# Moving the bulk load of x onto the semaphore of the x1 output stores, with the waits that count it

A Trainium2 kernel in raw Bass, reviewed for correctness before it was run.

## The reference

~~~python
import numpy as np
import jax
import jax.numpy as jnp
def _softmax(x, axis=-1):
    return jax.nn.softmax(x, axis=axis)
def _gelu(x):
    return jax.nn.gelu(x, approximate=True)
def _silu(x):
    return jax.nn.silu(x)
def _sigmoid(x):
    return jax.nn.sigmoid(x)
def _layernorm(x, axis=-1, eps=1e-05):
    m = jnp.mean(x, axis=axis, keepdims=True)
    v = jnp.var(x, axis=axis, keepdims=True)
    return (x - m) / jnp.sqrt(v + eps)
def _scatter_add(tgt, idx, src, axis=0):
    return tgt.at[idx].add(src)
def _segment_sum(src, seg, n):
    return jax.ops.segment_sum(src, seg, n)
kernel_name = 'mk_flamingo_gated_d1_seqx_r8_84c938'
def setup_inputs(seed: int=0):
    np.random.seed(seed)
    _w = jnp.asarray
    def _rec_inputs():
        import jax
        import jax.numpy as jnp
        _rk = jax.random.key(seed)
        x = -0.0002928 + 1 * jax.random.normal(jax.random.fold_in(_rk, 1), (32, 128, 128), jnp.float32)
        _lenS = 128 - jax.random.randint(jax.random.fold_in(_rk, 7), (32,), 0, max(1, 128 // 4) + 1, jnp.int32)
        _lenS2 = 128 - jax.random.randint(jax.random.fold_in(_rk, 8), (32,), 0, max(1, 128 // 4) + 1, jnp.int32)
        _ctx_1024P = jax.random.normal(jax.random.fold_in(_rk, 11), (32, 16, 128), jnp.float32)
        _ctx_1024c = jax.random.dirichlet(jax.random.fold_in(_rk, 511), 0.3 * jnp.ones((16,), jnp.float32), (32, 128))
        _ctx_1024t = jnp.einsum('bsk,bkd->bsd', _ctx_1024c, _ctx_1024P)
        _ctx_1024t = _ctx_1024t * jax.lax.rsqrt(jnp.mean(jnp.square(_ctx_1024t)) + 1e-12) * 0.953939
        ctx_1024 = -1.39393e-06 + 0.999914 * (_ctx_1024t + 0.3 * jax.random.normal(jax.random.fold_in(_rk, 611), (32, 128, 128), jnp.float32))
        _g = jax.random.normal(jax.random.fold_in(_rk, 9001), (2, 1), jnp.float32)
        _g = jnp.sign(_g) * jnp.maximum(jnp.abs(_g), 1.0) + (_g == 0) * 1.0
        g_xattn = _g[0]
        g_ffn = _g[1]
        return (x, ctx_1024, g_xattn, g_ffn)
    x, ctx_1024, g_xattn, g_ffn = _rec_inputs()
    def _L0_xattn_setup():
        import jax, jax.numpy as jnp
        import numpy as np
        DIM = 128
        HEADS = 16
        HEAD_DIM = DIM // HEADS
        SCALE = HEAD_DIM ** (-0.5)
        B, N, S = (2, 256, 256)
        def _slice_head(x, W_qkv, b_qkv, idx):
            b, l, _ = x.shape
            qkv = (x @ W_qkv + b_qkv).reshape(b, l, 3, HEADS, HEAD_DIM)
            return jnp.transpose(qkv[:, :, idx], (0, 2, 1, 3))
        key = jax.random.key(seed)
        ks = jax.random.split(key, 5)
        return {'query': jax.random.normal(ks[0], (B, N, DIM), dtype=jnp.float32), 'key': jax.random.normal(ks[1], (B, S, DIM), dtype=jnp.float32), 'value': jax.random.normal(ks[2], (B, S, DIM), dtype=jnp.float32), 'W_qkv': jax.random.normal(ks[3], (DIM, 3 * DIM), dtype=jnp.float32) * DIM ** (-0.5), 'b_qkv': jnp.zeros((3 * DIM,), dtype=jnp.float32), 'W_out': jax.random.normal(ks[4], (DIM, DIM), dtype=jnp.float32) * DIM ** (-0.5), 'b_out': jnp.zeros((DIM,), dtype=jnp.float32)}
    _L0_xattn_all = _L0_xattn_setup()
    _L0_xattn_in = {k: v for k, v in _L0_xattn_all.items() if k in ('W_qkv', 'b_qkv', 'W_out', 'b_out')}
    del _L0_xattn_all
    def _L0_ffn_setup():
        import jax, jax.numpy as jnp
        import numpy as np
        def _moe_forward(x, Wg, W1, b1, W2, b2):
            B, S, H = x.shape
            E = Wg.shape[1]
            tokens = x.reshape(-1, H)
            T = tokens.shape[0]
            C = -(-T // E)
            logits = tokens @ Wg
            gates = jax.nn.softmax(logits, axis=-1)
            idx = jnp.argmax(gates, axis=1)
            mask1 = jax.nn.one_hot(idx, E, dtype=gates.dtype)
            locations1 = jnp.cumsum(mask1, axis=0) - 1.0
            mask1 = mask1 * (locations1 < C).astype(gates.dtype)
            loc_s = jnp.sum(locations1 * mask1, axis=1).astype(jnp.int32)
            gates1 = jnp.sum(gates * mask1, axis=1)
            loc_oh = jax.nn.one_hot(loc_s, C, dtype=gates.dtype)
            dispatch = mask1[:, :, None] * loc_oh[:, None, :]
            combine = gates1[:, None, None] * dispatch
            expert_in = jnp.einsum('tec,th->ech', dispatch, tokens)
            hidden = jax.nn.relu(jnp.einsum('ech,ehf->ecf', expert_in, W1) + b1[:, None, :])
            expert_out = jnp.einsum('ecf,efh->ech', hidden, W2) + b2[:, None, :]
            out = jnp.einsum('tec,ech->th', combine, expert_out)
            return out.reshape(B, S, H)
        key = jax.random.key(seed)
        ks = jax.random.split(key, 6)
        B, S, H, F, E = (4, 256, 128, 512, 8)
        x = jax.random.normal(ks[0], (B, S, H), dtype=jnp.float32)
        Wg = jax.random.normal(ks[1], (H, E), dtype=jnp.float32) * (1.0 / np.sqrt(H))
        W1 = jax.random.normal(ks[2], (E, H, F), dtype=jnp.float32) * (1.0 / np.sqrt(H))
        b1 = jnp.zeros((E, F), dtype=jnp.float32)
        W2 = jax.random.normal(ks[3], (E, F, H), dtype=jnp.float32) * (1.0 / np.sqrt(F))
        b2 = jnp.zeros((E, H), dtype=jnp.float32)
        return {'x': x, 'Wg': Wg, 'W1': W1, 'b1': b1, 'W2': W2, 'b2': b2}
    _L0_ffn_all = _L0_ffn_setup()
    _L0_ffn_in = {k: v for k, v in _L0_ffn_all.items() if k in ('Wg', 'W1', 'b1', 'W2', 'b2')}
    del _L0_ffn_all
    return {'x': x, 'ctx_1024': ctx_1024, 'g_xattn': g_xattn, 'g_ffn': g_ffn, 'L0_xattn_W_qkv': _L0_xattn_in['W_qkv'], 'L0_xattn_b_qkv': _L0_xattn_in['b_qkv'], 'L0_xattn_W_out': _L0_xattn_in['W_out'], 'L0_xattn_b_out': _L0_xattn_in['b_out'], 'L0_ffn_Wg': _L0_ffn_in['Wg'], 'L0_ffn_W1': _L0_ffn_in['W1'], 'L0_ffn_b1': _L0_ffn_in['b1'], 'L0_ffn_W2': _L0_ffn_in['W2'], 'L0_ffn_b2': _L0_ffn_in['b2']}
def reference(x, ctx_1024, g_xattn, g_ffn, L0_xattn_W_qkv, L0_xattn_b_qkv, L0_xattn_W_out, L0_xattn_b_out, L0_ffn_Wg, L0_ffn_W1, L0_ffn_b1, L0_ffn_W2, L0_ffn_b2):
    import jax
    import jax.numpy as jnp
    def _L0_xattn_ref(query, key, value, W_qkv, b_qkv, W_out, b_out):
        import jax, jax.numpy as jnp
        import numpy as np
        DIM = 128
        HEADS = 16
        HEAD_DIM = DIM // HEADS
        SCALE = HEAD_DIM ** (-0.5)
        B, N, S = (2, 256, 256)
        def _slice_head(x, W_qkv, b_qkv, idx):
            b, l, _ = x.shape
            qkv = (x @ W_qkv + b_qkv).reshape(b, l, 3, HEADS, HEAD_DIM)
            return jnp.transpose(qkv[:, :, idx], (0, 2, 1, 3))
        q = _slice_head(query, W_qkv, b_qkv, 0)
        k = _slice_head(key, W_qkv, b_qkv, 1)
        v = _slice_head(value, W_qkv, b_qkv, 2)
        attn = jnp.einsum('bhnd,bhsd->bhns', q, k) * SCALE
        attn = jax.nn.softmax(attn, axis=-1)
        out = jnp.einsum('bhns,bhsd->bhnd', attn, v)
        out = jnp.transpose(out, (0, 2, 1, 3)).reshape(query.shape[0], query.shape[1], DIM)
        return out @ W_out + b_out
    def _L0_ffn_ref(x, Wg, W1, b1, W2, b2):
        import jax, jax.numpy as jnp
        import numpy as np
        def _moe_forward(x, Wg, W1, b1, W2, b2):
            B, S, H = x.shape
            E = Wg.shape[1]
            tokens = x.reshape(-1, H)
            T = tokens.shape[0]
            C = -(-T // E)
            logits = tokens @ Wg
            gates = jax.nn.softmax(logits, axis=-1)
            idx = jnp.argmax(gates, axis=1)
            mask1 = jax.nn.one_hot(idx, E, dtype=gates.dtype)
            locations1 = jnp.cumsum(mask1, axis=0) - 1.0
            mask1 = mask1 * (locations1 < C).astype(gates.dtype)
            loc_s = jnp.sum(locations1 * mask1, axis=1).astype(jnp.int32)
            gates1 = jnp.sum(gates * mask1, axis=1)
            loc_oh = jax.nn.one_hot(loc_s, C, dtype=gates.dtype)
            dispatch = mask1[:, :, None] * loc_oh[:, None, :]
            combine = gates1[:, None, None] * dispatch
            expert_in = jnp.einsum('tec,th->ech', dispatch, tokens)
            hidden = jax.nn.relu(jnp.einsum('ech,ehf->ecf', expert_in, W1) + b1[:, None, :])
            expert_out = jnp.einsum('ecf,efh->ech', hidden, W2) + b2[:, None, :]
            out = jnp.einsum('tec,ech->th', combine, expert_out)
            return out.reshape(B, S, H)
        return _moe_forward(x, Wg, W1, b1, W2, b2)
    x = x + jnp.tanh(g_xattn[0]) * _L0_xattn_ref(_layernorm(x, axis=-1), ctx_1024, ctx_1024, L0_xattn_W_qkv, L0_xattn_b_qkv, L0_xattn_W_out, L0_xattn_b_out)
    x = x + jnp.tanh(g_ffn[0]) * _L0_ffn_ref(_layernorm(x, axis=-1), L0_ffn_Wg, L0_ffn_W1, L0_ffn_b1, L0_ffn_W2, L0_ffn_b2)
    return x
_drawn_inputs = setup_inputs
def setup_inputs(seed=0):
    import zlib
    import numpy as np
    out = dict(_drawn_inputs(seed))
    spreads = {'L0_xattn_b_qkv': (0.0, 0.1),
     'L0_xattn_b_out': (0.0, 0.1),
     'L0_ffn_b1': (0.0, 0.36),
     'L0_ffn_b2': (0.0, 0.1)}
    factors = {}
    for name, (base, spread) in spreads.items():
        noise = np.random.default_rng([zlib.crc32(name.encode()), seed]).standard_normal(out[name].shape)
        drawn = base * np.exp(spread * noise) if base else spread * noise
        out[name] = jnp.asarray(drawn.astype(out[name].dtype))
    for name, factor in factors.items():
        out[name] = (out[name] * factor).astype(out[name].dtype)
    return out
~~~

## The kernel before

This version passed the check below.

Parts that the change does not touch are left out, as marked.

~~~python
from contextlib import ExitStack
import concourse.bass as bass
from concourse import mybir
F32 = mybir.dt.float32
BF16 = mybir.dt.bfloat16
U32 = mybir.dt.uint32
ALU = mybir.AluOpType
ACT = mybir.ActivationFunctionType
AX = mybir.AxisListType
P = 128
GB = 4
BODY = 8
EPS = 1e-5
Q_PARTS = (0, 0, 0, 1, 1, 2)
K_PARTS = (0, 1, 2, 0, 1, 0)
REC = 2 * P + 2
def flamingo_kernel(nc, x, ctx_in, g_xattn, g_ffn, w_qkv, b_qkv, w_out, b_out, wg, w1, b1, w2, b2, consts, out):
    B, L, D = x.shape
    E, _, F = w1.shape
    T = B * L
    CAP = -(-T // E)
    HEADS = 16
    HD = D // HEADS
    HV = 32
    SCALE = float(HD) ** -0.5
    NG = B // GB
    GT = GB * L
    SLOTS = len(Q_PARTS)
    KR = SLOTS * HD
    KM = KR + 2
    FC = F // P
    ET = CAP // P
    NONE = 2 * T
    LOOP0, LOOP1 = BODY, B - BODY
    FIRST, LAST = -8, 4 * (NG - 1) + 11
    assert L == P and D == P and CAP == 4 * P and F == 4 * P and E == 8
    with ExitStack() as ctx:
        def sb(name, shape, dt=F32):
            return ctx.enter_context(nc.sbuf_tensor(name, shape, dt))
        def ps(name):
            return ctx.enter_context(nc.psum_tensor(name, [P, 2, 512], F32))
        def sem(name):
            return ctx.enter_context(nc.semaphore(name))
        def sem2(name):
            return [sem(name + "0"), sem(name + "1")]
        rec_dram = nc.dram_tensor("rec_dram", (T, REC), F32).ap()
        S = ps("S")
        TS = ps("TS")
        O = ps("O")
        X = ps("X")
# ... lines 51 to 73 left out
        fence_p = sb("fence_p", [P, 1])
        x_sb = sb("x_sb", [P, B, D])
        c_sb = [sb(f"c_sb{i}", [P, GB, D]) for i in range(2)]
        cT = [sb(f"cT{i}", [P, GT]) for i in range(2)]
        xn = sb("xn", [P, GB, D])
        xnT = sb("xnT", [P, GT])
        st1 = sb("st1", [P, GB, 6])
        mv1 = sb("mv1", [P, GB, 2])
        rs1 = sb("rs1", [P, 2, GB])
        full = [sb(f"full_{s}", [P, GT]) for s in "qk"]
        rest = [sb(f"rest_{s}", [P, GT]) for s in "qk"]
        parts = [[sb(f"parts_{s}{i}", [P, 3, GT], BF16) for i in range(2)] for s in "qk"]
        qp = [sb(f"qp{i}", [P, HEADS, GT], BF16) for i in range(2)]
        kp = [sb(f"kp{i}", [P, HEADS, GT], BF16) for i in range(2)]
        vals = [sb(f"vals{i}", [P, GB, HEADS, HV]) for i in range(2)]
        ones_row = sb("ones_row", [2 * HEADS, GT], BF16)
        oraw = [sb(f"oraw{i}", [P, 4 * L]) for i in range(2)]
        negm = [sb(f"negm{i}", [P, HEADS]) for i in range(2)]
        mpart = [sb(f"mpart{i}", [P, 2, HEADS], BF16) for i in range(2)]
        mrow = [sb(f"mrow{i}", [2 * HEADS, P], BF16) for i in range(2)]
        prob = [sb(f"prob{i}", [P, HEADS * L]) for i in range(2)]
        rl = sb("rl", [P, HEADS])
        on = [sb(f"on{i}", [P, D]) for i in range(2)]
        onT = [sb(f"onT{i}", [P, L]) for i in range(2)]
        st2 = sb("st2", [P, GB, 6])
        mv2 = sb("mv2", [P, GB, 2])
        rs2 = sb("rs2", [P, 2, GB])
        rec = [sb(f"rec{i}", [P, GB, REC]) for i in range(2)]
        xn2T = sb("xn2T", [P, GT])
        lgs = sb("lgs", [P, GB, E])
        lmax = sb("lmax", [P, GB])
        ldif = sb("ldif", [P, GB, E])
        lexp = sb("lexp", [P, GB, E])
        lsum = sb("lsum", [P, GB])
        cand = sb("cand", [P, GB, E])
        choice = sb("choice", [P, GB])
        mask = sb("mask", [P, GB, E], BF16)
        seen = sb("seen", [P, E], BF16)
        seen_g = sb("seen_g", [P, E])
        at_e = sb("at_e", [P, GB, E])
        loc = sb("loc", [P, GB])
        over = sb("over", [P, GB])
        base = sb("base", [P, GB])
        slot = [sb(f"slot{i}", [P, GB], U32) for i in range(2)]
        w1s = [sb(f"w1s{i}", [P, F]) for i in range(2)]
        w2s = [sb(f"w2s{i}", [P, FC, D]) for i in range(2)]
        b1_all = sb("b1_all", [P, E, FC])
        b2_all = sb("b2_all", [P, E, D])
        b1_act = [sb(f"b1_act{i}", [P, 1, FC]) for i in range(2)]
        b1_dve = [sb(f"b1_dve{i}", [P, 1, FC]) for i in range(2)]
        xe = [sb(f"xe{i}", [P, ET, D]) for i in range(2)]
        xr = [sb(f"xr{i}", [P, ET, REC - D]) for i in range(2)]
        xeT = [sb(f"xeT{i}", [P, CAP]) for i in range(2)]
        hid = [qp[i][:, 0:8, :].rearrange("p h n -> p (h n)").bitcast(F32).rearrange("p (f n) -> p f n", f=FC)
               for i in range(2)]
        yb = sb("yb", [P, CAP])
        gate2 = [sb(f"gate2_{i}", [P, ET]) for i in range(2)]
        tok = [sb(f"tok{i}", [P, ET], U32) for i in range(2)]
        fin = [sb(f"fin{i}", [P, ET, D]) for i in range(2)]
        s_cst, s_wqkv, s_bias, s_late = sem("s_cst"), sem("s_wqkv"), sem("s_bias"), sem("s_late")
        s_zero, s_vset, s_tanh, s_pset = sem("s_zero"), sem("s_vset"), sem("s_tanh"), sem("s_pset")
        x_in = [sem(f"x_in{i}") for i in range(3)]
        c_in, q_in, k_in, m_in = sem2("c_in"), sem2("q_in"), sem2("k_in"), sem2("m_in")
        x1_out, sent = sem("x1_out"), sem2("sent")
        p_cT, p_xT, p_q, p_k, p_v = sem("p_cT"), sem("p_xT"), sem("p_q"), sem("p_k"), sem("p_v")
        g_zero = sem("g_zero")
        v_ones, g_vals = sem("v_ones"), sem("g_vals")
        p_back, a_O, s_ones = sem("p_back"), sem("a_O"), sem("s_ones")
        p_S, p_m, p_T, p_O, p_oT, p_at = sem("p_S"), sem("p_m"), sem("p_T"), sem("p_O"), sem("p_oT"), sem("p_at")
        p_nT, p_lg, p_pos = sem("p_nT"), sem("p_lg"), sem("p_pos")
        a_cT, a_xT, a_q, a_k, a_m = sem("a_cT"), sem("a_xT"), sem("a_q"), sem("a_k"), sem("a_m")
        a_exp, a_oT, a_nT, a_lexp = sem("a_exp"), sem("a_oT"), sem("a_nT"), sem("a_lexp")
        v_st1, v_mv1, v_xn, v_v, v_red, v_m1, v_m = (sem("v_st1"), sem("v_mv1"), sem("v_xn"), sem("v_v"), sem("v_red"),
                                                     sem("v_m1"), sem("v_m"))
        v_rl, v_on, v_x1, v_st2, v_mv2, g_xn2 = sem("v_rl"), sem("v_on"), sem("v_x1"), sem("v_st2"), sem("v_mv2"), sem("g_xn2")
        v_lg, v_ldif, v_route, v_mask, v_pos, v_place, v_slot = (sem("v_lg"), sem("v_ldif"), sem("v_route"), sem("v_mask"),
                                                                sem("v_pos"), sem("v_place"), sem("v_slot"))
        g_e1, g_rs1, g_e2, g_rs2, g_xb, q_split, k_split = (sem("g_e1"), sem("g_rs1"), sem("g_e2"), sem("g_rs2"), sem("g_xb"),
                                                           sem("q_split"), sem("k_split"))
        g_fence, a_qf, a_kf = sem("g_fence"), sem("a_qf"), sem("a_kf")
        q_rest, k_rest = sem("q_rest"), sem("k_rest")
        w1_in, w2_in, xe_in, xr_in, fin_out = sem2("w1_in"), sem2("w2_in"), sem2("xe_in"), sem2("xr_in"), sem2("fin_out")
        b12_in, v_b1 = sem("b12_in"), sem("v_b1")
        p_eT, p_H, p_Y = sem("p_eT"), sem("p_H"), sem("p_Y")
        a_eT, a_H, v_H, v_yb, v_gate2, v_tok, v_fin = (sem("a_eT"), sem("a_H"), sem("v_H"), sem("v_yb"), sem("v_gate2"),
                                                       sem("v_tok"), sem("v_fin"))
        x_v = x.rearrange("b p d -> p b d")
        out_v = out.rearrange("b p d -> p b d")
        out_rows = out.rearrange("b p d -> (b p) d")
        ctx_v = ctx_in.rearrange("b p d -> p b d")
        rec_v = rec_dram.rearrange("(e t p) c -> e p t c", t=ET, p=P)
        def per_batch(v, r, per=1):
            return v if r is None else r * (per * BODY) + v
        def per_group(v, r, per=1):
            return v if r is None else r * (per * BODY // GB) + v
        def is_batch(n):
            return 0 <= n < B
        def is_group(g):
            return 0 <= g < NG
        BATCH_TASKS = ("m", "at", "back", "oT")
        def x_tasks(c):
            j, g = c % GB, c // GB
            first = {1: ("v", g), 2: ("cT", g + 2), 3: ("k", g + 2)}.get(j)
            third = {2: ("lg", g - 2), 3: ("pos", g - 2)}.get(j)
            if g + 2 == 0:
                first, third = (first, ("k", 0)) if j == 2 else (None if j == 3 else first, third)
            second = {1: ("nT", g - 2), 2: ("xT", g + 2), 3: ("q", g + 2)}.get(j)
            bank0 = [("at", c - 5), ("m", c - 1), second]
            bank1 = [first, ("back", c - 4), third, ("oT", c - 4)]
            ok = lambda t: t is not None and (is_batch(t[1]) if t[0] in BATCH_TASKS else is_group(t[1]))
            return [[t for t in bank0 if ok(t)], [t for t in bank1 if ok(t)]]
        before = {}
        for bank in range(2):
            last = None
            for c in range(FIRST, LAST + 1):
                for t in x_tasks(c)[bank]:
                    before[t] = last
                    last = t
        emptied = {"v": v_v, "cT": a_cT, "k": a_kf, "lg": v_lg, "pos": v_pos, "nT": a_nT, "xT": a_xT, "q": a_qf,
# ... lines 193 to 219 left out
        def _(sp):
            sp.dma_start(x_sb[:, 0:GB, :], x_v[:, 0:GB, :]).then_inc(x_in[0], 16)
            sp.dma_start(cst[:], consts).then_inc(s_cst, 16)
            sp.dma_start(wqkv[:], w_qkv).then_inc(s_wqkv, 16)
# ... lines 224 to 231 left out
                sp.dma_start(w1s[e % 2][:], moved(w1[e % 2], at)).then_inc(w1_in[e % 2], 16)
            def load_w2(e, at):
                sp.dma_start(w2s[e % 2][:], moved(w2[e % 2].rearrange("(f p) n -> p f n", p=P), at)).then_inc(w2_in[e % 2], 16)
            scratch = sp.alloc_register("ready")
            def ready(*values):
                for v in values:
                    if not isinstance(v, int):
                        sp.reg_mov(scratch, v)
            def late_loads():
                sp.dma_start(x_sb[:, GB:2 * GB, :], x_v[:, GB:2 * GB, :]).then_inc(x_in[1], 16)
                sp.dma_start(bv[:], b_qkv[2 * D:3 * D].rearrange("(a n) -> a n", a=1).broadcast_to([P, D])).then_inc(s_late, 16)
                sp.dma_start(bout[:], b_out.rearrange("(a n) -> a n", a=1).broadcast_to([P, D])).then_inc(s_late, 16)
                sp.dma_start(wout[:], w_out).then_inc(s_late, 16)
                sp.dma_start(wg_sb[:], wg).then_inc(s_late, 16)
            pieces = [("k", s) for s in range(SLOTS)] + [("q", s) for s in range(SLOTS)]
            def pack(H, r, lo, hi):
                p = H % 2
                if lo == 0:
                    ready(per_batch(4 * (GB * H - 5) + 4, r, 4), per_group(H + 1, r))
                    if H >= 2:
                        sp.wait_ge(p_T, per_batch(4 * (GB * H - 5) + 4, r, 4))
                    sp.wait_ge(k_split, per_group(H + 1, r))
                    sp.wait_ge(a_k, per_group(H + 1, r))
                for side, s in pieces[lo:hi]:
                    if (side, s) == ("q", 0):
                        sp.wait_ge(q_split, per_group(H + 1, r))
                        sp.wait_ge(a_q, per_group(H + 1, r))
                    dst = (kp if side == "k" else qp)[p][s * HD:(s + 1) * HD, :, :]
                    src = parts[side == "k"][p][:, (K_PARTS if side == "k" else Q_PARTS)[s], :]
                    sp.dma_start(dst, src).then_inc((k_in if side == "k" else q_in)[p], 16)
            def step(c, r):
                j, g = c % GB, c // GB
                if j == 2 and is_group(g + 1):
                    pack(g + 1, r, 0, SLOTS)
                loads, stores = j == 0 and is_group(g + 2), j == 0 and is_group(g - 2)
                if j == 0:
                    ready(per_batch(c, r), per_group(g + 1, r), per_batch(GB * (g - 2) + GB, r))
                if is_batch(c - 1):
                    sp.wait_ge(a_m, per_batch(c, r))
                if is_batch(c - 1):
                    n, p = c - 1, (c - 1) % 2
                    G = n // GB
                    t0 = (n % GB) * L
                    sp.dma_start(qp[G % 2][KR:KM, :, t0:t0 + L], mrow[p][:]).then_inc(m_in[p], 16)
                if stores:
                    sp.wait_ge(v_x1, per_batch(GB * (g - 2) + GB, r))
                    sl = bass.ds(per_group((g - 2) * GB, r, GB), GB)
                    sp.dma_start(out_v[:, sl, :], rec[g % 2][:, :, D:2 * D]).then_inc(x1_out, 16)
                if loads:
                    if g + 2 >= 2:
                        sp.wait_ge(p_cT, per_group(g + 1, r))
                    sp.dma_start(c_sb[g % 2][:], ctx_v[:, bass.ds(per_group((g + 2) * GB, r, GB), GB), :]).then_inc(c_in[g % 2], 16)
                if j == 2 and is_group(g + 1):
                    pack(g + 1, r, SLOTS, 2 * SLOTS)
                if c == -8:
                    late_loads()
                if c == -7:
                    sp.dma_start(x_sb[:, 2 * GB:, :], x_v[:, 2 * GB:, :]).then_inc(x_in[2], 16)
                if c == -1:
                    sp.wait_ge(v_ones, 1)
                    for i in range(2):
                        sp.dma_start(kp[i][KR:KM, :, :], ones_row[:]).then_inc(s_ones, 16)
                if c == B + 2:
                    for e in range(2):
                        load_w1(e, None)
                        load_w2(e, None)
                    sp.dma_start(b1_all[:], b1.rearrange("e (f p) -> p e f", p=P),
                                 allow_slow_non_contiguous=True).then_inc(b12_in, 16)
                    sp.dma_start(b2_all[:], b2.rearrange("(a e) n -> a (e n)", a=1).broadcast_to([P, E * D])).then_inc(b12_in, 16)
            run_steps(step, sp)
            def load_xe(e, at):
                sp.dma_start(xe[e % 2][:], moved(rec_v[e % 2][:, :, 0:D], at)).then_inc(xe_in[e % 2], 16)
            def load_xr(e, at):
                sp.dma_start(xr[e % 2][:], moved(rec_v[e % 2][:, :, D:REC], at)).then_inc(xr_in[e % 2], 16)
            for p in range(2):
                sp.wait_ge(sent[p], 64 + 16 * GB * (NG // 2))
            for e in range(2):
                load_xe(e, None)
            for e in range(2):
                load_xr(e, None)
            sp.wait_ge(p_eT, 1)
            load_xe(2, 2 * CAP * REC)
            def loads(e, r):
                def at(v, per):
                    return v if r is None else r * (2 * per) + v
                w_at = at(e * D * F, D * F)
                xe_at, xr_at = at((e + 1) * CAP * REC, CAP * REC), at(e * CAP * REC + D, CAP * REC)
                turned, used, through = at(e, 1), at(4 * (e - 1), 4), at(e - 1, 1)
                ready(w_at * 4, xe_at * 4, xr_at * 4, turned, used, through)
                sp.wait_ge(p_H, used)
                load_w1(e, w_at)
                if e < E - 1:
                    sp.wait_ge(p_eT, turned)
                    load_xe(e + 1, xe_at)
                sp.wait_ge(p_Y, through)
                load_w2(e, w_at)
                sp.wait_ge(v_fin, through)
                load_xr(e, xr_at)
            with sp.Fori(0, (E - 4) // 2) as r:
                for e in (2, 3):
                    loads(e, r)
            for e in (E - 2, E - 1):
                loads(e, None)
            sp.wait_ge(x1_out, 16 * NG)
            for p in range(2):
                sp.wait_ge(fin_out[p], 16 * ET * (E // 2))
        @block.tensor
        def _(pe):
            def group_task(name, idx, r):
                bank_free(pe, name, idx, r)
                if name == "cT":
                    pe.wait_ge(c_in[idx % 2], per_group(16 * (idx // 2) + 16, r, 8))
                    if idx == 0:
                        pe.wait_ge(s_cst, 16)
                    for k in range(GB):
                        mm = nc.tensor.transpose(X[:, 1, k * L:(k + 1) * L], c_sb[idx % 2][:, k, :], ident)
                    mm.then_inc(p_cT, 1)
                elif name == "xT":
                    pe.wait_ge(v_xn, per_group(idx + 1, r))
                    for k in range(GB):
                        mm = nc.tensor.transpose(X[:, 0, k * L:(k + 1) * L], xn[:, k, :], ident)
                    mm.then_inc(p_xT, 1)
                elif name == "k":
                    pe.wait_ge(a_cT, per_group(idx + 1, r))
                    if idx == 0:
                        pe.wait_ge(s_vset, 1)
                    nc.tensor.matmul(X[:, 1, :], wk_dh[:], cT[idx % 2][:], start=True, stop=True).then_inc(p_k, 1)
                elif name == "q":
                    pe.wait_ge(a_xT, per_group(idx + 1, r))
                    nc.tensor.matmul(X[:, 0, :], wq_dh[:], xnT[:], start=True, stop=True).then_inc(p_q, 1)
                elif name == "v":
                    for k in range(GB):
                        mm = nc.tensor.matmul(X[:, 1, k * L:(k + 1) * L], cT[idx % 2][:, k * L:(k + 1) * L],
                                              wqkv[:, 2 * D:3 * D], start=True, stop=True)
                    mm.then_inc(p_v, 1)
                elif name == "nT":
                    pe.wait_ge(g_xn2, per_group(idx + 1, r))
                    for k in range(GB):
                        mm = nc.tensor.transpose(X[:, 0, k * L:(k + 1) * L], rec[idx % 2][:, k, 0:D], ident)
                    mm.then_inc(p_nT, 1)
                elif name == "lg":
                    pe.wait_ge(a_nT, per_group(idx + 1, r))
                    for k in range(GB):
                        mm = nc.tensor.matmul(X[:, 1, k * E:(k + 1) * E], xn2T[:, k * L:(k + 1) * L], wg_sb[:],
                                              start=True, stop=True)
                    mm.then_inc(p_lg, 1)
                elif name == "pos":
                    pe.wait_ge(v_mask, per_group(idx + 1, r))
                    for k in range(GB):
                        o = X[:, 1, k * E:(k + 1) * E]
                        nc.tensor.matmul(o, before_b[:], mask[:, k, :], start=True, stop=False)
                        for k2 in range(k):
                            nc.tensor.matmul(o, ones_b[:], mask[:, k2, :], start=False, stop=False)
                        mm = nc.tensor.matmul(o, ones_b[:], seen[:], start=False, stop=True)
                    mm.then_inc(p_pos, 1)
            def scores(n, q, r):
                G, t0 = n // GB, (n % GB) * L
                if q == 0 and n % GB == 0:
                    pe.wait_ge(q_in[G % 2], per_group(96 * (G // 2) + 96, r, 48))
                    pe.wait_ge(k_in[G % 2], per_group(96 * (G // 2) + 96, r, 48))
                if 4 * n + q >= 2:
# ... lines 393 to 507 left out
        def _(act):
# ... lines 509 to 526 left out
            def step(c, r):
# ... lines 528 to 536 left out
                if j == 2 and is_group(g + 2):
                    H = g + 2
# ... lines 539 to 557 left out
                if j == 2 and is_group(g + 2):
                    H = g + 2
# ... lines 560 to 567 left out
                if j == 1 and is_group(g - 2):
                    G = g - 2
# ... lines 570 to 579 left out
                if j == 2 and is_group(g - 2):
                    G = g - 2
# ... lines 582 to 609 left out
                for e in (2, 3):
                    expert(e, r)
            for e in (E - 2, E - 1):
                expert(e, None)
        @block.vector
        def _(dve):
            V = nc.vector
            def fence(i):
                return V.tensor_tensor(fence_v[:, i:i + 1], ident[:, 0:1], ident[:, 0:1], ALU.mult)
            def top(n, q, r):
                dve.wait_ge(p_S, per_batch(4 * n + q + 1, r, 4))
                if n >= 2 and q == 0:
                    dve.wait_ge(v_m, per_batch(n - 1, r))
                V.tensor_reduce(negm[n % 2][:, 4 * q:4 * q + 4], S[:, q % 2, :].rearrange("p (h k) -> p h k", h=4),
                                AX.X, ALU.max, negate=True).then_inc(v_red, 1)
            def split_copy(n, r):
                dve.wait_ge(v_red, per_batch(4 * n + 4, r, 4))
                if n >= 2:
                    dve.wait_ge(p_m, per_batch(n - 1, r))
                V.tensor_copy(mpart[n % 2][:, 0, :], negm[n % 2][:]).then_inc(v_m1, 1)
            def split_rest(n, r):
                dve.wait_ge(v_m1, per_batch(n + 1, r))
                V.tensor_tensor(mpart[n % 2][:, 1, :], negm[n % 2][:], mpart[n % 2][:, 0, :], ALU.subtract).then_inc(v_m, 1)
            def normalise(n, r):
                o = X[:, 1, :].rearrange("p (h v) -> p h v", v=HV)
                dve.wait_ge(p_back, per_batch(n + 1, r))
                if n >= 1:
                    dve.wait_ge(v_on, per_batch(n, r))
                V.reciprocal(rl[:], o[:, :, HD]).then_inc(v_rl, 1)
                dve.wait_ge(v_rl, per_batch(n + 1, r))
                if n >= 2:
                    dve.wait_ge(p_oT, per_batch(n - 1, r))
                V.tensor_tensor(on[n % 2][:].rearrange("p (h d) -> p h d", d=HD), o[:, :, 0:HD],
                                rl[:].unsqueeze(2).broadcast_to([P, HEADS, HD]), ALU.mult).then_inc(v_on, 1)
            def residual(n, r):
                dve.wait_ge(p_at, per_batch(n + 1, r))
                dve.wait_ge(g_xb, per_group(n // GB + 1, r))
                G, row1 = n // GB, rec[n // GB % 2][:, n % GB, D:2 * D]
                if n % GB == 0:
                    dve.wait_ge(sent[G % 2], per_group(64 * (G // 2) + 64, r, 32))
                    if G >= 1:
                        dve.wait_ge(x1_out, per_group(16 * G, r, 16))
                row = x_sb[:, bass.ds(per_batch(n, r), 1), :].rearrange("p o d -> p (o d)")
                V.tensor_tensor(row1, X[:, 0, 0:D], row, ALU.add).then_inc(v_x1, 1)
                dve.wait_ge(v_x1, per_batch(n + 1, r))
                V.bn_stats(st2[:, n % GB, :], row1).then_inc(v_st2, 1)
            def moments2(G, r):
                dve.wait_ge(v_st2, per_batch(GB * G + GB, r))
                fence(1)
                for k in range(GB):
                    mm = V.bn_aggr(mv2[:, k, :], st2[:, k, :])
                mm.then_inc(v_mv2, 1)
            def moments1(H, r):
                if H >= 1:
                    dve.wait_ge(v_xn, per_group(H, r))
                else:
                    dve.wait_ge(x_in[0], 16)
                if H in (1, 2):
                    dve.wait_ge(x_in[H], 16)
                fence(2)
                for k in range(GB):
                    row = x_sb[:, bass.ds(per_group(H * GB + k, r, GB), 1), :].rearrange("p o d -> p (o d)")
                    mm = V.bn_stats(st1[:, k, :], row)
                mm.then_inc(v_st1, 1)
            def gathered1(H, r):
                dve.wait_ge(v_st1, per_group(H + 1, r))
                fence(4)
                for k in range(GB):
                    mm = V.bn_aggr(mv1[:, k, :], st1[:, k, :])
                mm.then_inc(v_mv1, 1)
            def normed1(H, r, ks):
                if ks[0] == 0:
                    dve.wait_ge(g_rs1, per_group(H + 1, r))
                    if H >= 1:
                        dve.wait_ge(p_xT, per_group(H, r))
                for k in ks:
                    row = x_sb[:, bass.ds(per_group(H * GB + k, r, GB), 1), :].rearrange("p o d -> p (o d)")
                    mm = V.tensor_scalar(xn[:, k, :], row, mv1[:, k, 0:1], rs1[:, 1, k:k + 1], ALU.subtract, ALU.mult)
                return mm
            def value_rows(G, r):
                dve.wait_ge(p_v, per_group(G + 1, r))
                if G == 0:
                    dve.wait_ge(g_vals, 2)
                if G >= 2:
                    dve.wait_ge(p_O, per_batch(GB * (G - 2) + GB, r))
                V.tensor_tensor(vals[G % 2][:, :, :, 0:HD], X[:, 1, :].rearrange("p (k h d) -> p k h d", k=GB, d=HD),
                                bv[:].rearrange("p (h d) -> p h d", d=HD).unsqueeze(1).broadcast_to([P, GB, HEADS, HD]),
                                ALU.add).then_inc(v_v, 1)
            ROUTE = 4
            def route(G, r, n):
                def done(i):
                    dve.wait_ge(v_route, per_group(ROUTE * G + i, r, ROUTE))
                dve.wait_ge(v_lg, per_group(G + 1, r))
                V.tensor_reduce(lmax[:], lgs[:], AX.X, ALU.max).then_inc(v_route, 1)
                V.tensor_reduce(seen_g[:], mask[:].rearrange("p k e -> p e k"), AX.X, ALU.add)
                if is_batch(n):
                    split_copy(n, r)
                done(1)
                V.tensor_tensor(cand[:], lgs[:], lmax[:].unsqueeze(2).broadcast_to([P, GB, E]), ALU.is_lt).then_inc(v_route, 1)
                V.tensor_tensor(ldif[:], lgs[:], lmax[:].unsqueeze(2).broadcast_to([P, GB, E]), ALU.subtract).then_inc(v_ldif, 1)
                if is_batch(n):
                    split_rest(n, r)
                done(2)
                V.scalar_tensor_tensor(cand[:], cand[:], float(E), iota, ALU.mult, ALU.add).then_inc(v_route, 1)
                V.tensor_tensor(seen[:], seen[:], seen_g[:], ALU.add)
                done(3)
                V.tensor_reduce(choice[:], cand[:], AX.X, ALU.min).then_inc(v_route, 1)
                done(4)
                V.tensor_tensor(mask[:], iota, choice[:].unsqueeze(2).broadcast_to([P, GB, E]), ALU.is_equal).then_inc(v_mask, 1)
            PLACE = 2
            def logits(G, r):
                dve.wait_ge(p_lg, per_group(G + 1, r))
                if G >= 1:
                    dve.wait_ge(v_slot, per_group(G, r))
                V.tensor_copy(lgs[:].rearrange("p k e -> p (k e)"), X[:, 1, 0:GB * E]).then_inc(v_lg, 1)
            def positions(G, r):
# ... lines 726 to 858 left out
        def _(pool):
            G_ = nc.gpsimd
            def fence():
                return G_.tensor_tensor(fence_p[:], pool_c[:, 0, 0:1], pool_c[:, 0, 0:1], ALU.add).then_inc(g_fence, 1)
            def root(H, r, mv, rs, ready, e):
                pool.wait_ge(ready, per_group(H + 1, r))
                G_.tensor_tensor(rs[:, 0, :], mv[:, :, 1], pool_c[:, 0, :], ALU.add).then_inc(e, 1)
                pool.wait_ge(e, per_group(H + 1, r))
                return G_.tensor_tensor(rs[:, 1, :], rs[:, 0, :], pool_c[:, 1, :], ALU.pow)
            def norm2(G, r):
                to, spread = rec[G % 2][:, :, 0:D], [P, GB, D]
                root(G, r, mv2, rs2, v_mv2, g_e2)
                G_.tensor_tensor(to, rec[G % 2][:, :, D:2 * D], mv2[:, :, 0:1].broadcast_to(spread), ALU.subtract).then_inc(g_rs2, 1)
                pool.wait_ge(g_rs2, per_group(G + 1, r))
                G_.tensor_tensor(to, to, rs2[:, 1, :].unsqueeze(2).broadcast_to(spread), ALU.mult).then_inc(g_xn2, 1)
            def scatter(G, r):
                p = G % 2
                if G == 0:
                    for q in sent:
                        pool.wait_ge(q, 64)
                pool.wait_ge(v_slot, per_group(G + 1, r))
                if G == NG - 1:
                    pool.wait_ge(g_fence, NG - 1)
                fence()
                for k in range(GB):
                    G_.indirect_dma_start(rec_dram, bass.IndirectOffsetOnAxis(slot[p][:, k:k + 1], 0), rec[p][:, k, :], None,
                                          bounds_check=T - 1, oob_is_err=False).then_inc(sent[p], 16)
            def step(c, r):
                j, g = c % GB, c // GB
                if j == 0 and is_group(g - 2):
                    norm2(g - 2, r)
                if j == 0 and g - 3 == NG - 2:
                    scatter(NG - 2, None)
                if j == 1 and is_group(g + 2):
                    root(g + 2, r, mv1, rs1, v_mv1, g_e1).then_inc(g_rs1, 1)
                for i in {-7: (0, 1), 0: (2,), 1: (3,), 2: (4,), 3: (5,), 4: (6,), 5: (7,)}.get(c, ()):
                    zero_records(i)
                if j == 1 and is_group(g + 1):
                    split(pool, G_, 0, g + 1, r)
                if j == 2 and is_group(g + 1):
                    H = g + 1
                    pool.wait_ge(v_xn, per_group(H + 1, r))
                    if H <= 0:
                        pool.wait_ge(s_vset, 2)
                    rows = x_sb[:, bass.ds(per_group(H * GB, r, GB), GB), :]
                    G_.tensor_tensor(rows, rows, bout_g[:].unsqueeze(1).broadcast_to([P, GB, D]), ALU.add).then_inc(g_xb, 1)
                if j == 3 and is_group(g + 2) and g + 2 != 0:
                    split(pool, G_, 1, g + 2, r)
                if j == 3 and is_group(g - 2) and g - 2 != NG - 2:
                    scatter(g - 2, r)
            ZEROED = 8
            def zero_records(i):
                pool.dma_start(rec_dram[i * (T // ZEROED):(i + 1) * (T // ZEROED), :].rearrange("(p a) c -> p a c", p=P),
                               zeros[:].unsqueeze(1).broadcast_to([P, T // P // ZEROED, REC])).then_inc(sent[i % 2], 16)
            G_.memset(pool_c[:, 0, :], EPS)
            G_.memset(pool_c[:, 1, :], -0.5).then_inc(s_pset, 1)
            G_.memset(zeros[:], 0.0).then_inc(s_zero, 1)
            pool.wait_ge(s_zero, 1)
            for i in range(2):
                G_.memset(vals[i][:, :, :, HD:HV], 0.0).then_inc(g_zero, 1)
            pool.wait_ge(g_zero, 2)
            for i in range(2):
                G_.memset(vals[i][:, :, :, HD:HD + 1], 1.0).then_inc(g_vals, 1)
            pool.wait_ge(s_pset, 1)
            run_steps(step, pool)
            def rows_out(e, r):
                p = e % 2
                pool.wait_ge(v_fin, e + 1 if r is None else r * 2 + (e + 1))
                pool.wait_ge(v_tok, e + 1 if r is None else r * 2 + (e + 1))
                pool.wait_ge(g_fence, r * 2 + (NG + e))
                fence()
                for t in range(ET):
                    G_.indirect_dma_start(out_rows, bass.IndirectOffsetOnAxis(tok[p][:, t:t + 1], 0), fin[p][:, t, :], None,
                                          bounds_check=T - 1, oob_is_err=False).then_inc(fin_out[p], 16)
            pool.wait_ge(x1_out, 16 * NG)
            with pool.Fori(0, E // 2) as r:
                for e in (0, 1):
                    rows_out(e, r)
_INS = ['x', 'ctx_1024', 'g_xattn', 'g_ffn', 'L0_xattn_W_qkv', 'L0_xattn_b_qkv', 'L0_xattn_W_out', 'L0_xattn_b_out',
        'L0_ffn_Wg', 'L0_ffn_W1', 'L0_ffn_b1', 'L0_ffn_W2', 'L0_ffn_b2']
def kernel(**inputs):
    import numpy as _np
    import concourse.bacc as _bacc
    from concourse import mybir as _mybir
    from concourse.bass_utils import run_bass_kernel_spmd as _run
    nc = _bacc.Bacc("TRN2", target_bir_lowering=False, num_devices=1)
    arrays, args = {}, []
    for name in _INS:
        a = _np.ascontiguousarray(inputs[name])
        arrays[f"in_{name}_dram"] = a
        args.append(nc.dram_tensor(f"in_{name}_dram", a.shape, _mybir.dt.from_np(a.dtype), kind="ExternalInput").ap())
    n_b, n_e, n_k = inputs['x'].shape[0], inputs['L0_ffn_Wg'].shape[1], GB
    tokens = _np.arange(n_b * P, dtype=_np.float32).reshape(n_b, P).T
    consts = _np.concatenate([_np.eye(P), _np.triu(_np.ones((P, P)), 1),
                              _np.tile(_np.arange(n_e), (P, n_k)), 2 * n_b * P - tokens], axis=1).astype(_np.float32)
    arrays["in_consts_dram"] = consts
    args.append(nc.dram_tensor("in_consts_dram", consts.shape, _mybir.dt.float32, kind="ExternalInput").ap())
    shape = tuple(inputs['x'].shape)
    args.append(nc.dram_tensor("out_0_dram", shape, _mybir.dt.float32, kind="ExternalOutput").ap())
    flamingo_kernel(nc, *args)
    r = _run(nc, [arrays], core_ids=[0])
    return r.results[0]["out_0_dram"]
~~~

## The change

The change drops one semaphore by shrinking `x_in` to a pair. The large load of the remaining x groups, `x_sb[:, 2 * GB:, :]`, now signals `x1_out`, which otherwise counts the per-group stores of x1. That load is issued long before the first store, the first 16 counts of `x1_out` are meant to show that the load has landed, and `moments1` for group 2 waits for them. The final waits in the sync and gpsimd streams rise by 16 to cover the load as well as all stores.

~~~diff
--- before.py
+++ after.py
@@ -131,9 +131,9 @@
         tok = [sb(f"tok{i}", [P, ET], U32) for i in range(2)]
         fin = [sb(f"fin{i}", [P, ET, D]) for i in range(2)]
         s_cst, s_wqkv, s_bias, s_late = sem("s_cst"), sem("s_wqkv"), sem("s_bias"), sem("s_late")
         s_zero, s_vset, s_tanh, s_pset = sem("s_zero"), sem("s_vset"), sem("s_tanh"), sem("s_pset")
-        x_in = [sem(f"x_in{i}") for i in range(3)]
+        x_in = sem2("x_in")
         c_in, q_in, k_in, m_in = sem2("c_in"), sem2("q_in"), sem2("k_in"), sem2("m_in")
         x1_out, sent = sem("x1_out"), sem2("sent")
         p_cT, p_xT, p_q, p_k, p_v = sem("p_cT"), sem("p_xT"), sem("p_q"), sem("p_k"), sem("p_v")
         g_zero = sem("g_zero")
@@ -285,9 +285,9 @@
                     pack(g + 1, r, SLOTS, 2 * SLOTS)
                 if c == -8:
                     late_loads()
                 if c == -7:
-                    sp.dma_start(x_sb[:, 2 * GB:, :], x_v[:, 2 * GB:, :]).then_inc(x_in[2], 16)
+                    sp.dma_start(x_sb[:, 2 * GB:, :], x_v[:, 2 * GB:, :]).then_inc(x1_out, 16)
                 if c == -1:
                     sp.wait_ge(v_ones, 1)
                     for i in range(2):
                         sp.dma_start(kp[i][KR:KM, :, :], ones_row[:]).then_inc(s_ones, 16)
@@ -331,9 +331,9 @@
                 for e in (2, 3):
                     loads(e, r)
             for e in (E - 2, E - 1):
                 loads(e, None)
-            sp.wait_ge(x1_out, 16 * NG)
+            sp.wait_ge(x1_out, 16 + 16 * NG)
             for p in range(2):
                 sp.wait_ge(fin_out[p], 16 * ET * (E // 2))
         @block.tensor
         def _(pe):
@@ -663,10 +663,12 @@
                 if H >= 1:
                     dve.wait_ge(v_xn, per_group(H, r))
                 else:
                     dve.wait_ge(x_in[0], 16)
-                if H in (1, 2):
-                    dve.wait_ge(x_in[H], 16)
+                if H == 1:
+                    dve.wait_ge(x_in[1], 16)
+                if H == 2:
+                    dve.wait_ge(x1_out, 16)
                 fence(2)
                 for k in range(GB):
                     row = x_sb[:, bass.ds(per_group(H * GB + k, r, GB), 1), :].rearrange("p o d -> p (o d)")
                     mm = V.bn_stats(st1[:, k, :], row)
@@ -929,9 +931,9 @@
                 fence()
                 for t in range(ET):
                     G_.indirect_dma_start(out_rows, bass.IndirectOffsetOnAxis(tok[p][:, t:t + 1], 0), fin[p][:, t, :], None,
                                           bounds_check=T - 1, oob_is_err=False).then_inc(fin_out[p], 16)
-            pool.wait_ge(x1_out, 16 * NG)
+            pool.wait_ge(x1_out, 16 + 16 * NG)
             with pool.Fori(0, E // 2) as r:
                 for e in (0, 1):
                     rows_out(e, r)
 _INS = ['x', 'ctx_1024', 'g_xattn', 'g_ffn', 'L0_xattn_W_qkv', 'L0_xattn_b_qkv', 'L0_xattn_W_out', 'L0_xattn_b_out',
~~~

## The check

The check is the build for the chip, then a run in the instruction-level simulator with its race detector on. The run must end, and the outputs must be finite and agree with the reference within bounds. The ways it can end:

A. it passes
B. a data race: two accesses to the same memory (SBUF, PSUM or DRAM) that nothing orders, a PSUM bank conflict among them
C. a semaphore race: a wait that different increments can meet, or an increment or clear that is not ordered with a wait and can change what the wait sees
D. deadlock or hang: instructions wait on each other for ever, whether the build finds the cycle, the simulator stops, or the run times out
E. NaN or inf turns up in an output or on the way
F. wrong values: finite, but they differ from the reference by more than the check allows
G. a read of memory that was never written or still holds another tile's data, or an access out of bounds
H. the build refuses the kernel: no space, an operand or instruction that the hardware rules do not allow, or a check of the builder such as low-precision accumulation
I. the chip stops the program with an error

## The review, before the run

**Increments on `x1_out`.** The load at `c == -7` adds 16. One store per group at `j == 0` and `is_group(g - 2)`, so c = 8, 12, ..., 36, adds 8 × 16. The total is 144. Both final waits ask for `16 + 16 * NG` = 144. No hang there, and `rows_out` still begins only after every x1 store has landed.

**The load and its readers.** `moments1` with H == 2 waits for `x1_out` ≥ 16. Store 0 needs `v_x1` ≥ 4, and residual(3) comes later on the same Vector stream. Only the load can meet this wait. Groups 3 to 7 follow in Vector order, and the Pool update of `x_sb` follows through `v_xn`. H == 2 is a peeled step, so no loop register is involved. Safe.

**`x_in[0]` and `x_in[1]`.** Each carries one load and one wait value. `late_loads` still uses `x_in[1]`. Safe.

**The unchanged wait in `residual`.** `dve.wait_ge(x1_out, per_group(16 * G, r, 16))` guards the overwrite of `rec[G % 2][:, :, D:2 * D]`, which store G-2 reads. Before the change, 16·G meant stores 0 to G-1. Those were all the stores that could have been issued, since store G needs `v_x1` ≥ 4G+4, which follows this wait. The wait was stricter than the buffer needed, but it was met only by the full sum of everything in flight.

Now 16·G is the load plus G-1 stores. By count that is stores 0 to G-2, exactly what the buffer needs. The trouble is that store G-1 can already be in flight and increments the same semaphore.

Worked for G = 2, n = 8:
- The wait is `x1_out` ≥ 32, and the load has certainly given 16.
- Store 0 (from `rec[0]`) is issued after `v_x1` ≥ 4.
- Store 1 (from `rec[1]`) is issued at SP step 12 after `v_x1` ≥ 8. Residual(7) gives that, just before residual(8) reaches its wait.
- Between store 0 and store 1, SP waits on `a_m` and `v_x1`, never on `x1_out`.
- Residual(4) waits only for ≥ 16, which the load already satisfies.

Unless some other wait shows store 0 complete first, the missing 16 can come from store 0, from store 1, or from 8 of each. The Trainium skill's "DMA: Bandwidth & Descriptors" says a DMA's engines post their increments separately, that completion is not FIFO per issuing engine, and that two DMAs in flight on one semaphore can pass a wait early. Sharing the SP queue does not order them. In that case residual(8) could write `rec[0]` while store 0 still reads it.

The same count applies at every later G. At G = 7 the wait is 112 while 128 may have been issued.

**Could another wait save `rec`?** `sent[G % 2]` ≥ `64 * (G // 2) + 64` proves the scatter of group G-2 is done, but does not count the plain store to `out`. `g_xb` says nothing about store G-2. No other wait on `x1_out` closes the gap.

**Timing and values.** Stores 0 and 1 are four batch steps apart, and each moves 256 KiB. In a simulated run store 0 should be long finished, so the numbers should come out right. The detector judges ordering rather than luck. The ambiguous wait comes before the write it guards, so a semaphore race is likelier as the first report than a data race on `rec`.

**Not touched.** Shapes, dtypes, PSUM banks and arithmetic are unchanged. One semaphore fewer cannot exhaust the supply.

The place that deserves least trust is the `x1_out` wait in `residual`, from G = 2 on.

Chances: A 11%, B 9%, C 76%, D 1%, E 0.5%, F 1%, G 0.5%, H 0.5%, I 0.5%.

Forecast: C

## The result

The version failed with a semaphore race.

~~~text
SemaphoreRace: DVE (I-4766) waits for semaphore $118 x1_out >= 96, which can be met by SP (I-269) (incremented it to 96) and also by SP (I-296) (incremented it to 112): on hardware the wait may pass after either.
~~~

## The repair

A later version passed the same check. Against the failing version:

~~~diff
--- before.py
+++ after.py
@@ -128,19 +128,19 @@
                for i in range(2)]
         yb = sb("yb", [P, CAP])
         gate2 = [sb(f"gate2_{i}", [P, ET]) for i in range(2)]
         tok = [sb(f"tok{i}", [P, ET], U32) for i in range(2)]
         fin = [sb(f"fin{i}", [P, ET, D]) for i in range(2)]
         s_cst, s_wqkv, s_bias, s_late = sem("s_cst"), sem("s_wqkv"), sem("s_bias"), sem("s_late")
         s_zero, s_vset, s_tanh, s_pset = sem("s_zero"), sem("s_vset"), sem("s_tanh"), sem("s_pset")
         x_in = sem2("x_in")
         c_in, q_in, k_in, m_in = sem2("c_in"), sem2("q_in"), sem2("k_in"), sem2("m_in")
-        x1_out, sent = sem("x1_out"), sem2("sent")
+        x1_out, sent = sem2("x1_out"), sem2("sent")
         p_cT, p_xT, p_q, p_k, p_v = sem("p_cT"), sem("p_xT"), sem("p_q"), sem("p_k"), sem("p_v")
         g_zero = sem("g_zero")
         v_ones, g_vals = sem("v_ones"), sem("g_vals")
         p_back, a_O, s_ones = sem("p_back"), sem("a_O"), sem("s_ones")
         p_S, p_m, p_T, p_O, p_oT, p_at = sem("p_S"), sem("p_m"), sem("p_T"), sem("p_O"), sem("p_oT"), sem("p_at")
         p_nT, p_lg, p_pos = sem("p_nT"), sem("p_lg"), sem("p_pos")
         a_cT, a_xT, a_q, a_k, a_m = sem("a_cT"), sem("a_xT"), sem("a_q"), sem("a_k"), sem("a_m")
         a_exp, a_oT, a_nT, a_lexp = sem("a_exp"), sem("a_oT"), sem("a_nT"), sem("a_lexp")
         v_st1, v_mv1, v_xn, v_v, v_red, v_m1, v_m = (sem("v_st1"), sem("v_mv1"), sem("v_xn"), sem("v_v"), sem("v_red"),
@@ -270,29 +270,30 @@
                     sp.wait_ge(a_m, per_batch(c, r))
                 if is_batch(c - 1):
                     n, p = c - 1, (c - 1) % 2
                     G = n // GB
                     t0 = (n % GB) * L
                     sp.dma_start(qp[G % 2][KR:KM, :, t0:t0 + L], mrow[p][:]).then_inc(m_in[p], 16)
                 if stores:
                     sp.wait_ge(v_x1, per_batch(GB * (g - 2) + GB, r))
                     sl = bass.ds(per_group((g - 2) * GB, r, GB), GB)
-                    sp.dma_start(out_v[:, sl, :], rec[g % 2][:, :, D:2 * D]).then_inc(x1_out, 16)
+                    sp.dma_start(out_v[:, sl, :], rec[g % 2][:, :, D:2 * D]).then_inc(x1_out[g % 2], 16)
                 if loads:
                     if g + 2 >= 2:
                         sp.wait_ge(p_cT, per_group(g + 1, r))
                     sp.dma_start(c_sb[g % 2][:], ctx_v[:, bass.ds(per_group((g + 2) * GB, r, GB), GB), :]).then_inc(c_in[g % 2], 16)
                 if j == 2 and is_group(g + 1):
                     pack(g + 1, r, SLOTS, 2 * SLOTS)
                 if c == -8:
                     late_loads()
                 if c == -7:
-                    sp.dma_start(x_sb[:, 2 * GB:, :], x_v[:, 2 * GB:, :]).then_inc(x1_out, 16)
+                    for i, (lo, hi) in enumerate(((2 * GB, B // 2), (B // 2, B))):
+                        sp.dma_start(x_sb[:, lo:hi, :], x_v[:, lo:hi, :]).then_inc(x1_out[i], 16)
                 if c == -1:
                     sp.wait_ge(v_ones, 1)
                     for i in range(2):
                         sp.dma_start(kp[i][KR:KM, :, :], ones_row[:]).then_inc(s_ones, 16)
                 if c == B + 2:
                     for e in range(2):
                         load_w1(e, None)
                         load_w2(e, None)
                     sp.dma_start(b1_all[:], b1.rearrange("e (f p) -> p e f", p=P),
@@ -326,19 +327,20 @@
                 sp.wait_ge(p_Y, through)
                 load_w2(e, w_at)
                 sp.wait_ge(v_fin, through)
                 load_xr(e, xr_at)
             with sp.Fori(0, (E - 4) // 2) as r:
                 for e in (2, 3):
                     loads(e, r)
             for e in (E - 2, E - 1):
                 loads(e, None)
-            sp.wait_ge(x1_out, 16 + 16 * NG)
+            for q in x1_out:
+                sp.wait_ge(q, 16 + 16 * (NG // 2))
             for p in range(2):
                 sp.wait_ge(fin_out[p], 16 * ET * (E // 2))
         @block.tensor
         def _(pe):
             def group_task(name, idx, r):
                 bank_free(pe, name, idx, r)
                 if name == "cT":
                     pe.wait_ge(c_in[idx % 2], per_group(16 * (idx // 2) + 16, r, 8))
                     if idx == 0:
@@ -641,39 +643,39 @@
                     dve.wait_ge(p_oT, per_batch(n - 1, r))
                 V.tensor_tensor(on[n % 2][:].rearrange("p (h d) -> p h d", d=HD), o[:, :, 0:HD],
                                 rl[:].unsqueeze(2).broadcast_to([P, HEADS, HD]), ALU.mult).then_inc(v_on, 1)
             def residual(n, r):
                 dve.wait_ge(p_at, per_batch(n + 1, r))
                 dve.wait_ge(g_xb, per_group(n // GB + 1, r))
                 G, row1 = n // GB, rec[n // GB % 2][:, n % GB, D:2 * D]
                 if n % GB == 0:
                     dve.wait_ge(sent[G % 2], per_group(64 * (G // 2) + 64, r, 32))
-                    if G >= 1:
-                        dve.wait_ge(x1_out, per_group(16 * G, r, 16))
+                    dve.wait_ge(x1_out[G % 2], per_group(16 * (G // 2) + 16, r, 8))
                 row = x_sb[:, bass.ds(per_batch(n, r), 1), :].rearrange("p o d -> p (o d)")
                 V.tensor_tensor(row1, X[:, 0, 0:D], row, ALU.add).then_inc(v_x1, 1)
                 dve.wait_ge(v_x1, per_batch(n + 1, r))
                 V.bn_stats(st2[:, n % GB, :], row1).then_inc(v_st2, 1)
             def moments2(G, r):
                 dve.wait_ge(v_st2, per_batch(GB * G + GB, r))
                 fence(1)
                 for k in range(GB):
                     mm = V.bn_aggr(mv2[:, k, :], st2[:, k, :])
                 mm.then_inc(v_mv2, 1)
             def moments1(H, r):
                 if H >= 1:
                     dve.wait_ge(v_xn, per_group(H, r))
                 else:
                     dve.wait_ge(x_in[0], 16)
                 if H == 1:
                     dve.wait_ge(x_in[1], 16)
                 if H == 2:
-                    dve.wait_ge(x1_out, 16)
+                    for q in x1_out:
+                        dve.wait_ge(q, 16)
                 fence(2)
                 for k in range(GB):
                     row = x_sb[:, bass.ds(per_group(H * GB + k, r, GB), 1), :].rearrange("p o d -> p (o d)")
                     mm = V.bn_stats(st1[:, k, :], row)
                 mm.then_inc(v_st1, 1)
             def gathered1(H, r):
                 dve.wait_ge(v_st1, per_group(H + 1, r))
                 fence(4)
                 for k in range(GB):
@@ -926,19 +928,20 @@
             def rows_out(e, r):
                 p = e % 2
                 pool.wait_ge(v_fin, e + 1 if r is None else r * 2 + (e + 1))
                 pool.wait_ge(v_tok, e + 1 if r is None else r * 2 + (e + 1))
                 pool.wait_ge(g_fence, r * 2 + (NG + e))
                 fence()
                 for t in range(ET):
                     G_.indirect_dma_start(out_rows, bass.IndirectOffsetOnAxis(tok[p][:, t:t + 1], 0), fin[p][:, t, :], None,
                                           bounds_check=T - 1, oob_is_err=False).then_inc(fin_out[p], 16)
-            pool.wait_ge(x1_out, 16 + 16 * NG)
+            for q in x1_out:
+                pool.wait_ge(q, 16 + 16 * (NG // 2))
             with pool.Fori(0, E // 2) as r:
                 for e in (0, 1):
                     rows_out(e, r)
 _INS = ['x', 'ctx_1024', 'g_xattn', 'g_ffn', 'L0_xattn_W_qkv', 'L0_xattn_b_qkv', 'L0_xattn_W_out', 'L0_xattn_b_out',
         'L0_ffn_Wg', 'L0_ffn_W1', 'L0_ffn_b1', 'L0_ffn_W2', 'L0_ffn_b2']
 def kernel(**inputs):
     import numpy as _np
     import concourse.bacc as _bacc
     from concourse import mybir as _mybir
~~~

## Why

**The fault.** Two lines make it together. The change gives `x1_out` an extra 16 in `sp.dma_start(x_sb[:, 2 * GB:, :], x_v[:, 2 * GB:, :]).then_inc(x1_out, 16)`. It leaves the wait in `residual` as it was: `dve.wait_ge(x1_out, per_group(16 * G, r, 16))`.

**Why the old wait was unambiguous.** Store G cannot start before `v_x1` reaches 4G + 4, and the Vector stream raises it that far only after this wait. When the wait is reached, at most stores 0 to G-1 have been issued. They sum to 16·G, so the wait needed every increment that could exist.

**What the extra 16 does.** The most that can have been issued is now the load plus G stores, 16·G + 16. The wait still asks for 16·G, one DMA less than the total, so either of the last two stores can meet it, unless an earlier wait has already settled which increments have arrived.

**The message, in numbers.** The value 96 is 16·G for G = 6, so the waiter is `residual(24)`, about to start overwriting the x1 columns of `rec[0]`.
- Load plus stores 0 to 4 gives 16 + 80 = 96. By that count, I-269 is store 4, which reads `rec[0]`.
- Store 5 gives 112. By that count, I-296 is store 5, which reads `rec[1]`.
- The `v_x1` wait before store 5 asks for 24. `residual(23)` provides that, and it stands before `residual(24)` in the Vector stream.
- The wait before it, at G = 5, asks for 80, which the load and stores 0 to 3 are enough to supply. It says nothing of store 4.

So both stores can be in flight when the wait for 96 is reached.

**The repair.** It makes `x1_out` a pair indexed by parity, as `rec` is. The store now signals `x1_out[g % 2]`. The wait becomes `dve.wait_ge(x1_out[G % 2], per_group(16 * (G // 2) + 16, r, 8))`.

For G = 6 this asks for 64 on `x1_out[0]`: one load piece (16) plus stores 0, 2 and 4 (48). The next increment there is store 6, which needs `v_x1` ≥ 28 and therefore follows the wait. The wait is again the full sum, and it includes the store that reads the buffer about to be overwritten. That cures the ordering and does not merely quiet the check.

**Supporting lines.**
- The load is cut in two pieces, so both counters start at 16 and one formula serves both parities.
- `moments1(2)` waits for both counters, because the later groups need both pieces.
- The final waits become 16 + 16·4 = 80 on each semaphore.
- Dropping `if G >= 1` plays no part in the cure. At G = 0 the new wait asks only for the load's 16.

**A smaller repair, not run.** Keep one semaphore and ask for `16 * G + 16` in `residual`. That restores the full sum and, as before the change, also waits for store G-1.

**Not settled.** The same arithmetic applies from G = 2 on. Nothing shown says why the tool named G = 6, whether `rec[0]` was in fact overwritten early in that run, or whether a data race would have been reported as well.

## On a chip

Yes, it can do harm: the Trainium skill's "DMA: Bandwidth & Descriptors" says that two DMAs in flight on one semaphore can let a wait pass before the earlier one has landed, because their engines' increments mix. By the code, VectorE could then overwrite `rec[G % 2]` while the store of group G-2 still reads it, putting wrong rows in `out`, although `rows_out` may later rewrite some of those rows. No chip run is shown, and with a step of four batches between stores the early pass may be rare.

## The review in hindsight

The forecast was right. The deciding step compared the wait with everything that could have been issued: "The trouble is that store G-1 can already be in flight and increments the same semaphore." It also showed that the unchanged 16·G had been the full sum before the change, and that the `sent` wait covers the scatter but does not count the plain store.

The trip worked out was G = 2, with a wait for 32. The report names 96, which is G = 6. The review's remark that the same count applies at every later G covers that case.

One step was loose: "Between store 0 and store 1, SP waits on `a_m` and `v_x1`, never on `x1_out`." The list is incomplete, since `pack` also waits on `p_T`, `k_split`, `a_k`, `q_split` and `a_q`, and the context load waits on `p_cT`. None of these is a wait on `x1_out`.

## What to carry to other kernels

When a semaphore takes on another DMA's increments, recompute every wait on it, not only the final totals. For each wait, add up all increments that may have been issued when it is reached; if the sum exceeds the wait value, a later DMA may be able to stand in for the one that matters, unless an earlier wait has already settled which increments have arrived. Issuing both DMAs from the same queue does not help. In the repair, one counter per buffer makes each wait equal to the full sum, because the next store on a counter cannot be issued before the wait; check that again in any other kernel.
